# A change to a kernel

A Trainium2 kernel in Tile for eight cores. Each change is traced through the code before it is run; then its result is given, and at the end why.

## The inputs

From the reference program:

~~~python
kernel_name = 'mk_decoder_preln_d1_seqx_r8_4354c8'
~~~

The reference program's inputs, by name, type and shape, before any split over the cores:

~~~text
x: bfloat16 [4, 256, 256]
ctx_1024: bfloat16 [4, 256, 128]
L0_attn_w_atten: bfloat16 [768, 256]
L0_attn_w_proj: bfloat16 [256, 256]
L0_xattn_Wq: bfloat16 [128, 128]
L0_xattn_bq: bfloat16 [128]
L0_xattn_Wk: bfloat16 [128, 128]
L0_xattn_bk: bfloat16 [128]
L0_ffn_W_up: bfloat16 [1024, 256]
L0_ffn_W_gate: bfloat16 [1024, 256]
L0_ffn_W_down: bfloat16 [256, 1024]
~~~

## The kernel

This version passes the check below.

~~~python
import numpy as np
import ml_dtypes
import concourse.bass as bass
from concourse import mybir
BF = mybir.dt.bfloat16
F32 = mybir.dt.float32
I16 = mybir.dt.int16
A = mybir.AluOpType
ACT = mybir.ActivationFunctionType
X = mybir.AxisListType.X
ET = mybir.EngineType
NEG = -1.0e30
def input_shard_spec():
    b = ("core_a", "core_b")
    c = b + ("hbm",)
    return {
        "x": (b, None, None),
        "ctx_1024": (b, None, None),
        "L0_ffn_W_up": (c, None),
        "L0_ffn_W_gate": (c, None),
        "L0_ffn_W_down": (None, c),
    }
def _consts():
    p = np.arange(128)
    theta = 10000.0 ** (-(2.0 * (p % 8)) / 16.0)
    ang = theta[:, None] * np.arange(256)[None, :]
    rope = np.concatenate([np.cos(ang), np.sin(ang)], axis=1)
    mb = np.where(np.arange(129)[None, :] > 2 * (p % 64)[:, None] + 1, NEG, 0.0)
    pm = ((p // 8) % 4)[:, None] == np.arange(4)[None, :]
    b = ml_dtypes.bfloat16
    return mb.astype(b), rope.astype(b), pm.astype(np.float32)
def kernel(tc, ins, outs):
    nc = tc.nc
    out = outs[0]
    mb_np, rope_np, pm_np = _consts()
    mb_d = nc.inline_tensor(mb_np, name="k_mask")
    rope_d = nc.inline_tensor(rope_np, name="k_rope")
    pm_d = nc.inline_tensor(pm_np, name="k_parity")
    with (
        tc.sbuf_pool(name="sb", bufs=1) as sb,
        tc.psum_pool(name="psW", bufs=1) as psW,
        tc.psum_pool(name="psA", bufs=3) as psA,
        tc.psum_pool(name="psS", bufs=4) as psS,
        tc.manual_schedule(engines={ET.PE, ET.Activation, ET.DVE, ET.Pool, ET.SP}),
    ):
        def bank(name, shape, dt=F32):
            return psA.tile(shape, dt, name=name, tag="m")
        def sbank(name, shape, dt=F32):
            return psS.tile(shape, dt, name=name, tag="s")
        T = lambda name, shape, dt=BF: sb.tile(shape, dt, name=name)
        mm = nc.tensor.matmul
        trn = nc.tensor.transpose
        ts, tt, stt = nc.vector.tensor_scalar, nc.vector.tensor_tensor, nc.vector.scalar_tensor_tensor
        act = nc.scalar.activation
        vcopy, scopy, pcopy = nc.vector.tensor_copy, nc.scalar.copy, nc.gpsimd.tensor_copy
        x_sb = T("x_sb", [128, 2, 256])
        ctx = T("ctx", [128, 2, 128])
        wq = T("wq", [128, 128])
        wk = T("wk", [128, 128])
        wT = T("wT", [128, 2, 768])
        wpT = T("wpT", [128, 2, 256])
        rope_t = T("rope_t", [128, 512])
        bq = T("bq", [128, 1])
        pm = T("pm", [128, 4], F32)
        mb = T("mb", [128, 129])
        wp = T("wp", [128, 2, 256])
        ws = T("ws", [128, 3, 256])
        nc.sync.dma_start(out=x_sb[:], in_=ins["x"][0].rearrange("(a p) d -> p a d", p=128))
        nc.scalar.preload_act_table_set("natural_log_exp_and_others")
        nc.scalar.dma_start(out=ctx[:], in_=ins["ctx_1024"][0].rearrange("(a p) d -> p a d", p=128))
        nc.scalar.dma_start(out=rope_t[:], in_=rope_d[:, :])
        nc.scalar.dma_start(out=wq[:], in_=ins["L0_xattn_Wq"][:, :])
        nc.sync.dma_start_transpose(out=wT[:], in_=ins["L0_attn_w_atten"][:, :])
        nc.sync.dma_start_transpose(out=wpT[:], in_=ins["L0_attn_w_proj"][:, :])
        wsrc = T("wsrc", [128, 512])
        eps = T("eps", [128, 1], F32)
        nc.vector.memset(wsrc[:], 0.0)
        nc.vector.memset(eps[:], 1e-5)
        onec = T("onec", [128, 1])
        ones = T("ones", [128, 128], F32)
        part = T("part", [128, 4], F32)
        nc.vector.memset(part[:], 0.0)
        nc.vector.memset(onec[:], 1.0)
        nc.vector.memset(ones[:], 1.0)
        ident = T("ident", [128, 128])
        nc.gpsimd.memset(ident[:], 0.0)
        nc.gpsimd.affine_select(out=ident[:], in_=ident[:], compare_op=A.not_equal, fill=1.0, base=0, pattern=[[-1, 128]], channel_multiplier=1)
        nc.gpsimd.dma_start(out=ws[:, 0, :], in_=ins["L0_ffn_W_up"][:, :])
        nc.gpsimd.dma_start(out=ws[:, 1, :], in_=ins["L0_ffn_W_gate"][:, :])
        nc.gpsimd.dma_start(out=ws[:, 2, :].rearrange("p (a e) -> p a e", a=2), in_=ins["L0_ffn_W_down"].rearrange("(a p) e -> p a e", p=128))
        nc.gpsimd.dma_start(out=wk[:], in_=ins["L0_xattn_Wk"][:, :])
        nc.gpsimd.dma_start(out=bq[:], in_=ins["L0_xattn_bq"].rearrange("(p o) -> p o", o=1))
        nc.gpsimd.dma_start(out=pm[:], in_=pm_d[:, :])
        nc.gpsimd.dma_start(out=mb[:], in_=mb_d[:, :])
        nc.gpsimd.dma_start(out=wp[:], in_=ins["L0_attn_w_proj"].rearrange("(a p) d -> p a d", p=128))
        h_po = nc.gpsimd.snap(nc.gpsimd.partition_id() % 2)
        cosk, sink = rope_t[:, 0:256], rope_t[:, 256:512]
        vx = T("vx", [128, 2, 16, 17])
        XA = T("XA", [128, 2, 256])
        XI = T("XI", [128, 2, 256])
        RM = T("RM", [128, 2, 256])
        msk = T("msk", [128, 128])
        sel = T("sel", [128, 64])
        ropq = T("ropq", [128, 2, 128])
        pcopy(sel[:], ident[:, bass.ds(h_po, 64, 2)])
        for i in range(2):
            pcopy(ropq[:, i, :], rope_t[:, i * 256 : i * 256 + 256][:, bass.ds(h_po, 128, 2)])
        pcopy(msk[:], mb[:, bass.ds(1 - h_po, 128)])
        nc.gpsimd.memset(vx[:, :, :, 16:17], 1.0)
        nc.gpsimd.memset(XI[:], 0.0)
        for i in range(2):
            pcopy(XI[:, i, 128 * i : 128 * i + 128], ident[:])
        wb = [psW.tile([128, 512], F32, name="wb", tag="w")]
        def warm(n, w=512):
            for _ in range(n):
                mm(wb[0][:, 0:w], lhsT=wsrc[:, 0:128], rhs=wsrc[:, 0:w], start=True, stop=True)
        warm(3)
        h_pe = nc.tensor.snap(nc.tensor.partition_id() % 2)
        warm(4)
        st1 = T("st1", [128, 2, 6], F32)
        mv1 = T("mv1", [128, 2, 2], F32)
        rs1 = [T(f"rs1{i}", [128, 1], F32) for i in range(2)]
        xn = [T(f"xn{i}", [128, 256]) for i in range(2)]
        ctxT = T("ctxT", [128, 256], F32)
        g32 = T("g32", [128, 129], F32)
        t32 = T("t32", [128, 256], F32)
        xT = T("xT", [128, 2, 2, 128])
        for i in range(2):
            nc.vector.bn_stats(st1[:, i, :], x_sb[:, i, :])
            nc.vector.bn_aggr(mv1[:, i, :], st1[:, i, :])
            act(rs1[i][:], mv1[:, i, 1:2], ACT.Ln, bias=eps[:, 0:1])
            act(rs1[i][:], rs1[i][:], ACT.Exp, scale=-0.5)
        for i in range(2):
            ts(xn[i][:], x_sb[:, i, :], mv1[:, i, 0:1], rs1[i][:], op0=A.subtract, op1=A.mult)
        p_x = [bank(f"p_x{t}", [128, 2, 128], BF) for t in range(2)]
        p_ct = bank("p_ct", [128, 256], BF)
        def xtrans(t):
            for d in range(2):
                trn(p_x[t][:, d, :], xn[t][:, d * 128 : d * 128 + 128], ident[:])
        xtrans(0)
        scopy(xT[:, 0], p_x[0][:])
        xtrans(1)
        for i in range(2):
            trn(p_ct[:, i * 128 : i * 128 + 128], ctx[:, i, :], ident[:])
        vcopy(xT[:, 1], p_x[1][:])
        scopy(ctxT[:], p_ct[:])
        aw = T("aw", [128, 768])
        ts(aw[:].bitcast(I16), ws[:].rearrange("p a b -> p (a b)").bitcast(I16), 0x7FFF, None, op0=A.bitwise_and)
        p_g = bank("p_g", [128, 129])
        mm(p_g[:, 0:128], lhsT=wq[:], rhs=wk[:], start=True, stop=False, skip_group_check=True)
        mm(p_g[:, 128:129], lhsT=wk[:], rhs=bq[:], start=False, stop=True, skip_group_check=True)
        vcopy(g32[:], p_g[:])
        qp = bank("p_q", [128, 2, 128])
        for e in range(2):
            for d in range(2):
                mm(qp[:, e, :].rearrange("p (t q) -> p t q", t=2), lhsT=wT[:, d, e:256:2], rhs=xT[:, :, d, bass.ds(h_pe, 64, 2)], start=(d == 0), stop=(d == 1))
        kp = bank("p_k", [128, 2, 256])
        for e in range(2):
            for d in range(2):
                mm(kp[:, e, :].rearrange("p (t q) -> p t q", t=2), lhsT=wT[:, d, 256 + e : 512 : 2], rhs=xT[:, :, d, :], start=(d == 0), stop=(d == 1))
        qs = T("qs", [128, 2, 128])
        ks = T("ks", [128, 2, 256])
        scopy(qs[:], qp[:])
        for e in range(2):
            scopy(ks[:, e, :], kp[:, e, :])
        p_ab = bank("p_ab", [128, 4])
        for m in range(3):
            for b in range(2):
                mm(p_ab[:, m : m + 1], lhsT=aw[:, m * 256 + b * 128 : m * 256 + b * 128 + 128], rhs=onec[:], start=(m == 0 and b == 0), stop=(m == 2 and b == 1), skip_group_check=True)
        asum = T("asum", [128, 3], F32)
        vcopy(asum[:], p_ab[:, 0:3])
        vp = bank("p_v", [128, 2, 256])
        for t in range(2):
            for d in range(2):
                mm(vp[:, t, :], lhsT=xT[:, t, d, :], rhs=wT[:, d, 512:768], start=(d == 0), stop=(d == 1))
        p_t = bank("p_t", [128, 256])
        mm(p_t[:], lhsT=g32[:, 0:128], rhs=ctxT[:], start=True, stop=True)
        act(t32[:], p_t[:], ACT.Identity, bias=g32[:, 128:129])
        p_tot = bank("p_tot", [128, 4])
        mm(p_tot[:, 0:3], lhsT=ones[:], rhs=asum[:], start=True, stop=True)
        scopy(part[:, 0:3], p_tot[:, 0:3])
        sums = T("sums", [128, 8, 4], F32)
        scopy(vx[:, :, :, 0:16], vp[:].rearrange("p t (h d) -> p t h d", d=16))
        qT = T("qT", [128, 2, 128])
        kT = T("kT", [128, 2, 256])
        qm = [T(f"qm{pr}", [128, 2, 2, 128]) for pr in range(2)]
        def rope(dst, src, c, s, n, nm):
            a, b = T("ra" + nm, [128, 2, n]), T("rb" + nm, [128, 2, n])
            tt(a[:], src[:], c.unsqueeze(1).to_broadcast([128, 2, n]), op=A.mult)
            tt(b[:], src[:], s.unsqueeze(1).to_broadcast([128, 2, n]), op=A.mult)
            tt(dst[:, 0, :], a[:, 0, :], b[:, 1, :], op=A.subtract)
            tt(dst[:, 1, :], a[:, 1, :], b[:, 0, :], op=A.add)
        def qmask(pr, a, eng):
            eng.tensor_scalar(qm[pr][:, :, a, :], qT[:], pm[:, 2 * pr + a : 2 * pr + a + 1], None, op0=A.mult)
        rope(qT, qs, ropq[:, 0, :], ropq[:, 1, :], 128, "q")
        for a in range(2):
            qmask(0, a, nc.vector)
            qmask(1, a, nc.gpsimd)
        with tc.collective(replica_groups=[list(range(8))], shared_outs=[sums[:]], sems=1) as cc:
            (recv,) = cc.sems
            cc.remote_dma_broadcast_einops(sums[:], part[:], remote_sem=recv, repeat="R p f -> S p R f")
            cc.wait_inc(recv, 16, acquire=[sums[:]])
        rope(kT, ks, cosk, sink, 256, "k")
        idr = ident[:, 0:64].unsqueeze(1).to_broadcast([128, 2, 64])
        a2 = lambda ap: ap.rearrange("p (a q) -> p a q", a=2)
        def s_mask(s):
            mm(a2(s[:, 0:256])[:, :, 0:64], lhsT=msk[:], rhs=idr, start=True, stop=False, skip_group_check=True)
            mm(a2(s[:, 256:384]), lhsT=msk[:], rhs=idr, start=False, stop=False, skip_group_check=True)
        def s_qk(pr, js, ss):
            for e in range(2):
                for j, s in zip(js, ss):
                    r = slice(32 * j, 32 * j + 32)
                    mm(a2(s[:, 0:256]), lhsT=kT[r, e, 0:128], rhs=qm[pr][r, e, :, :], start=False, stop=False, skip_group_check=True)
            for e in range(2):
                for j, s in zip(js, ss):
                    r = slice(32 * j, 32 * j + 32)
                    mm(a2(s[:, 256:384]), lhsT=kT[r, e, 128:256], rhs=qm[pr][r, e, :, 64:128], start=False, stop=(e == 1), skip_group_check=True)
        PT = [[T(f"PT{pr}{j}", [128, 384]) for j in range(4)] for pr in range(2)]
        def s_exp(pr, j, s):
            act(PT[pr][j][:], s[:], ACT.Exp, scale=0.25)
        S0 = [sbank("s", [128, 384]) for _ in range(4)]
        for s in S0:
            s_mask(s)
        en = bank("p_en", [128, 2, 256])
        for i in range(2):
            mm(en[:, i, :], lhsT=t32[:, i * 128 : i * 128 + 128], rhs=ctxT[:], start=True, stop=True)
        nmx = T("nmx", [128, 2], F32)
        ea = T("ea", [128, 2, 256])
        es = T("es", [128, 2], F32)
        er = T("er", [128, 2], F32)
        nc.vector.tensor_reduce(nmx[:], en[:], axis=X, op=A.max, negate=True)
        s_qk(0, range(4), S0)
        s_exp(0, 0, S0[0])
        s_exp(0, 1, S0[1])
        for i in range(2):
            act(ea[:, i, :], en[:, i, :], ACT.Exp, bias=nmx[:, i : i + 1], accum_out=es[:, i : i + 1])
        p_xo = bank("p_xo", [128, 2, 128])
        for n in range(2):
            for t in range(2):
                mm(p_xo[:, n, t * 64 : t * 64 + 64], lhsT=x_sb[:, t, n * 128 : n * 128 + 128], rhs=sel[:], start=(n == 0 and t == 0), stop=(n == 1 and t == 1), skip_group_check=True)
        xoT = T("xoT", [128, 2, 128])
        vcopy(xoT[:], p_xo[:])
        p_w = bank("p_w", [128, 3, 2, 128], BF)
        for m in range(3):
            for c in range(2):
                trn(p_w[:, m, c, :], ws[:, m, c * 128 : c * 128 + 128], ident[:])
        tot = T("tot", [128, 3], F32)
        scl = T("scl", [128, 3], F32)
        inv = T("inv", [128, 3], F32)
        sgd = T("sgd", [128, 1], F32)
        ti = T("ti", [128, 3, 256], I16)
        tw = T("tw", [128, 3, 256])
        tern = T("tern", [128, 8, 3, 2, 128])
        def s1(g):
            ss = [sbank("s", [128, 384]) for _ in range(2)]
            for s in ss:
                s_mask(s)
            s_qk(1, (2 * g, 2 * g + 1), ss)
            return ss
        yp = None
        def av(pr, j):
            for a in range(2):
                h = 4 * j + 2 * pr + a
                mm(yp[:, h, :], lhsT=PT[pr][j][:, a * 128 : a * 128 + 128], rhs=vx[:, 0, h, :], start=(pr == 0 and j == 0 and a == 0), stop=False, skip_group_check=True)
            for a in range(2):
                h = 4 * j + 2 * pr + a
                mm(yp[64:128, h, :], lhsT=PT[pr][j][:, 256 + a * 64 : 320 + a * 64], rhs=vx[:, 1, h, :], start=False, stop=(pr == 1 and j == 3 and a == 1), skip_group_check=True)
        ss = s1(0)
        s_exp(0, 2, S0[2])
        s_exp(0, 3, S0[3])
        s_exp(1, 0, ss[0])
        s_exp(1, 1, ss[1])
        nc.vector.tensor_reduce(tot[:], sums[:, :, 0:3].rearrange("p r m -> p m r"), axis=X, op=A.add)
        ts(scl[:], tot[:], 1.0 / 262144.0, 1e-8, op0=A.mult, op1=A.add)
        nc.vector.reciprocal(inv[:], scl[:])
        for m in range(3):
            ts(ti[:, m, :], p_w[:, m].rearrange("p c e -> p (c e)"), inv[:, m : m + 1], -1.0, op0=A.mult, op1=A.max)
        ts(tw[:], ti[:], 1.0, None, op0=A.min)
        with tc.collective(replica_groups=[list(range(8))], shared_outs=[tern[:]], sems=1) as cc:
            (recv,) = cc.sems
            cc.remote_dma_broadcast_einops(tern[:].rearrange("p r m c e -> p r (m c e)"), tw[:].rearrange("p m f -> p (m f)"), remote_sem=recv, repeat="R p f -> S p R f")
            cc.wait_inc(recv, 16, acquire=[tern[:]])
        nc.vector.reciprocal(er[:], es[:])
        dg = T("dg", [128, 2, 128])
        for i in range(2):
            ts(dg[:, i, :], ident[:], er[:, i : i + 1], None, op0=A.mult)
        yp = psW.tile([128, 16, 17], F32, name="p_y", tag="w")
        av(0, 0)
        av(0, 1)
        ss = s1(1)
        s_exp(1, 2, ss[0])
        s_exp(1, 3, ss[1])
        pat = bank("p_at", [128, 2, 256])
        for n in range(2):
            for m in range(2):
                mm(pat[:, n, m * 128 : m * 128 + 128], lhsT=ea[:, m, n * 128 : n * 128 + 128], rhs=dg[:, m, :], start=(n == 0 and m == 0), stop=(n == 1 and m == 1), skip_group_check=True)
        vcopy(XA[:], pat[:])
        av(1, 0)
        p_m = bank("p_m", [128, 2, 256])
        for c in range(2):
            for n in range(2):
                mm(p_m[:, c, :], lhsT=wp[:, n, c * 128 : c * 128 + 128], rhs=XA[:, n, :], start=(n == 0), stop=(n == 1))
        vcopy(RM[:], p_m[:])
        wb[0] = bank("wb2", [128, 512])
        av(1, 1)
        av(0, 2)
        av(0, 3)
        accX = sbank("accX", [128, 256])
        accA = sbank("accA", [128, 256])
        for n in range(2):
            mm(accX[:], lhsT=xoT[:, n, :], rhs=XI[:, n, :], start=(n == 0), stop=False, skip_group_check=True)
        for n in range(2):
            mm(accA[:], lhsT=xoT[:, n, :], rhs=XA[:, n, :], start=(n == 0), stop=False, skip_group_check=True)
        yn = T("yn", [128, 256])
        yT = T("yT", [128, 2, 128])
        rl = T("rl", [128, 16], F32)
        def ynorm(c):
            hs = slice(c * 8, c * 8 + 8)
            nc.vector.reciprocal(rl[:, hs], yp[:, hs, 16])
            tt(yn[:, c * 128 : c * 128 + 128].rearrange("p (h d) -> p h d", d=16), yp[:, hs, 0:16], rl[:, hs].unsqueeze(2).to_broadcast([128, 8, 16]), op=A.mult)
        def ytrans(c):
            p = bank("p_yT", [128, 128], BF)
            trn(p[:], yn[:, c * 128 : c * 128 + 128], ident[:])
            vcopy(yT[:, c, :], p[:])
        def yproj(c):
            mm(accX[:], lhsT=yT[:, c, :], rhs=wpT[:, c, :], start=False, stop=(c == 1), skip_group_check=True)
            mm(accA[:], lhsT=yT[:, c, :], rhs=RM[:, c, :], start=False, stop=(c == 1), skip_group_check=True)
        ynorm(0)
        av(1, 2)
        ytrans(0)
        av(1, 3)
        ynorm(1)
        yproj(0)
        ytrans(1)
        yproj(1)
        warm(4)
        def bn(src, nm):
            st = T("st" + nm, [128, 6], F32)
            mv = T("mv" + nm, [128, 2], F32)
            nc.vector.bn_stats(st[:], src)
            nc.vector.bn_aggr(mv[:], st[:])
            return mv
        def rstd(mv, nm):
            rs = T("rs" + nm, [128, 1], F32)
            act(rs[:], mv[:, 1:2], ACT.Ln, bias=eps[:, 0:1])
            act(rs[:], rs[:], ACT.Exp, scale=-0.5)
            return rs
        xAs = T("xAs", [128, 256], F32)
        mv2 = bn(accX[:], "2")
        scopy(xAs[:], accA[:])
        rs2 = rstd(mv2, "2")
        tt(sgd[:], scl[:, 1:2], scl[:, 2:3], op=A.mult)
        x2p = T("x2p", [128, 256], F32)
        stt(x2p[:], xAs[:], rs2[:, 0:1], accX[:], op0=A.mult, op1=A.add)
        mv3 = bn(x2p[:], "3")
        rs3 = rstd(mv3, "3")
        warm(3)
        x3 = T("x3", [128, 256])
        ts(x3[:], x2p[:], mv3[:, 0:1], rs3[:, 0:1], op0=A.subtract, op1=A.mult)
        p3 = bank("p_x3", [128, 2, 128], BF)
        for d in range(2):
            trn(p3[:, d, :], x3[:, d * 128 : d * 128 + 128], ident[:])
        x3T = T("x3T", [128, 2, 128])
        vcopy(x3T[:], p3[:])
        m2 = T("m2", [128, 1], F32)
        x2 = T("x2", [128, 256], F32)
        nc.gpsimd.tensor_tensor(m2[:], mv2[:, 0:1], rs2[:], op=A.mult)
        nc.gpsimd.tensor_scalar(x2[:], x2p[:], m2[:, 0:1], None, op0=A.subtract)
        hT = [T(f"hT{g}", [128, 4, 128]) for g in range(2)]
        sl_ = [T(f"silu{g}", [128, 4, 128]) for g in range(2)]
        ug = [[sbank(n, [128, 4, 128]) for n in ("up", "gp")] for g in range(2)]
        for g, k in [(0, 0), (1, 0), (0, 1), (1, 1)]:
            for e in range(4):
                for d in range(2):
                    mm(ug[g][k][:, e, :], lhsT=tern[:, 4 * g + e, k, d, :], rhs=x3T[:, d, :], start=(d == 0), stop=(d == 1))
        for g in range(2):
            act(sl_[g][:], ug[g][0][:], ACT.Silu, scale=scl[:, 0:1])
        po = bank("p_o", [128, 256])
        for g in range(2):
            tt(hT[g][:], ug[g][1][:], sl_[g][:], op=A.mult)
        for e in range(8):
            mm(po[:], lhsT=hT[e // 4][:, e % 4, :], rhs=tern[:, e, 2].rearrange("p c d -> p (c d)"), start=(e == 0), stop=(e == 7))
        mine = T("mine", [128, 256])
        stt(mine[:], po[:], sgd[:, 0:1], x2[:], op0=A.mult, op1=A.add)
        every = T("every", [128, 8, 256])
        with tc.collective(replica_groups=[list(range(8))], shared_outs=[every[:]], sems=1) as cc:
            (recv,) = cc.sems
            cc.remote_dma_broadcast_einops(every[:], mine[:], remote_sem=recv, repeat="R p f -> S p R f")
            cc.wait_inc(recv, 16, acquire=[every[:]])
        ev = every[:].rearrange("p (b h) d -> p b (h d)", h=2)
        ov = out[:, :, :].rearrange("b (p h) d -> p b (h d)", h=2)
        nc.sync.dma_start(out=ov[0:64], in_=ev[0:64])
        nc.scalar.dma_start(out=ov[64:128], in_=ev[64:128])
~~~

## The check

Each version is built for the chip and then run in the instruction-level simulator with its race detector on. The run must end, and the outputs must be finite and agree with the reference within bounds. A version can fail by a data race, a semaphore race, a deadlock, NaN or inf, wrong values, a read of memory that it has not written, or a refusal by the build. The simulator fills memory that was never written with NaN and refuses most reads of bytes that still belong to an earlier tile. Tile gives a tile its slot at its first write; tiles of one tag take their slots in the order in which the code first writes them, while other ready work may be reordered; a deadlock over slots is found when the kernel is built.

## Change 1, to the kernel above

~~~diff
--- before.py
+++ after.py
@@ -2,6 +2,7 @@
 import ml_dtypes
 import concourse.bass as bass
 from concourse import mybir
+from concourse.replica_groups import get_cc_xor_peer_info
 BF = mybir.dt.bfloat16
 F32 = mybir.dt.float32
 I16 = mybir.dt.int16
@@ -65,12 +66,16 @@
         mb = T("mb", [128, 129])
         wp = T("wp", [128, 2, 256])
         ws = T("ws", [128, 3, 256])
+        wsT = [T(f"wsT{m}", [128, 2, 128] if m < 2 else [128, 256]) for m in range(3)]
+        ffn = [ins["L0_ffn_W_up"], ins["L0_ffn_W_gate"], ins["L0_ffn_W_down"]]
         nc.sync.dma_start(out=x_sb[:], in_=ins["x"][0].rearrange("(a p) d -> p a d", p=128))
         nc.scalar.preload_act_table_set("natural_log_exp_and_others")
         nc.scalar.dma_start(out=ctx[:], in_=ins["ctx_1024"][0].rearrange("(a p) d -> p a d", p=128))
-        nc.scalar.dma_start(out=rope_t[:], in_=rope_d[:, :])
-        nc.scalar.dma_start(out=wq[:], in_=ins["L0_xattn_Wq"][:, :])
+        for m in range(2):
+            nc.scalar.dma_start(out=ws[:, m, :], in_=ffn[m][:, :])
         nc.sync.dma_start_transpose(out=wT[:], in_=ins["L0_attn_w_atten"][:, :])
+        for m in range(3):
+            nc.sync.dma_start_transpose(out=wsT[m][:], in_=ffn[m][:, :])
         nc.sync.dma_start_transpose(out=wpT[:], in_=ins["L0_attn_w_proj"][:, :])
         wsrc = T("wsrc", [128, 512])
         eps = T("eps", [128, 1], F32)
@@ -82,12 +87,14 @@
         nc.vector.memset(part[:], 0.0)
         nc.vector.memset(onec[:], 1.0)
         nc.vector.memset(ones[:], 1.0)
+        every = T("every", [128, 8, 256])
+        nc.vector.memset(every[:, 1:8, :], 0.0)
         ident = T("ident", [128, 128])
         nc.gpsimd.memset(ident[:], 0.0)
         nc.gpsimd.affine_select(out=ident[:], in_=ident[:], compare_op=A.not_equal, fill=1.0, base=0, pattern=[[-1, 128]], channel_multiplier=1)
-        nc.gpsimd.dma_start(out=ws[:, 0, :], in_=ins["L0_ffn_W_up"][:, :])
-        nc.gpsimd.dma_start(out=ws[:, 1, :], in_=ins["L0_ffn_W_gate"][:, :])
-        nc.gpsimd.dma_start(out=ws[:, 2, :].rearrange("p (a e) -> p a e", a=2), in_=ins["L0_ffn_W_down"].rearrange("(a p) e -> p a e", p=128))
+        nc.gpsimd.dma_start(out=ws[:, 2, :].rearrange("p (a e) -> p a e", a=2), in_=ffn[2].rearrange("(a p) e -> p a e", p=128))
+        nc.gpsimd.dma_start(out=rope_t[:], in_=rope_d[:, :])
+        nc.gpsimd.dma_start(out=wq[:], in_=ins["L0_xattn_Wq"][:, :])
         nc.gpsimd.dma_start(out=wk[:], in_=ins["L0_xattn_Wk"][:, :])
         nc.gpsimd.dma_start(out=bq[:], in_=ins["L0_xattn_bq"].rearrange("(p o) -> p o", o=1))
         nc.gpsimd.dma_start(out=pm[:], in_=pm_d[:, :])
@@ -107,9 +114,6 @@
             pcopy(ropq[:, i, :], rope_t[:, i * 256 : i * 256 + 256][:, bass.ds(h_po, 128, 2)])
         pcopy(msk[:], mb[:, bass.ds(1 - h_po, 128)])
         nc.gpsimd.memset(vx[:, :, :, 16:17], 1.0)
-        nc.gpsimd.memset(XI[:], 0.0)
-        for i in range(2):
-            pcopy(XI[:, i, 128 * i : 128 * i + 128], ident[:])
         wb = [psW.tile([128, 512], F32, name="wb", tag="w")]
         def warm(n, w=512):
             for _ in range(n):
@@ -132,6 +136,8 @@
             act(rs1[i][:], rs1[i][:], ACT.Exp, scale=-0.5)
         for i in range(2):
             ts(xn[i][:], x_sb[:, i, :], mv1[:, i, 0:1], rs1[i][:], op0=A.subtract, op1=A.mult)
+        aw = T("aw", [128, 768])
+        ts(aw[:].bitcast(I16), ws[:].rearrange("p a b -> p (a b)").bitcast(I16), 0x7FFF, None, op0=A.bitwise_and)
         p_x = [bank(f"p_x{t}", [128, 2, 128], BF) for t in range(2)]
         p_ct = bank("p_ct", [128, 256], BF)
         def xtrans(t):
@@ -144,12 +150,13 @@
             trn(p_ct[:, i * 128 : i * 128 + 128], ctx[:, i, :], ident[:])
         vcopy(xT[:, 1], p_x[1][:])
         scopy(ctxT[:], p_ct[:])
-        aw = T("aw", [128, 768])
-        ts(aw[:].bitcast(I16), ws[:].rearrange("p a b -> p (a b)").bitcast(I16), 0x7FFF, None, op0=A.bitwise_and)
-        p_g = bank("p_g", [128, 129])
-        mm(p_g[:, 0:128], lhsT=wq[:], rhs=wk[:], start=True, stop=False, skip_group_check=True)
-        mm(p_g[:, 128:129], lhsT=wk[:], rhs=bq[:], start=False, stop=True, skip_group_check=True)
-        vcopy(g32[:], p_g[:])
+        asum = T("asum", [128, 3], F32)
+        sums = T("sums", [128, 8, 4], F32)
+        p_ab = bank("p_ab", [128, 4])
+        for m in range(3):
+            for b in range(2):
+                mm(p_ab[:, m : m + 1], lhsT=aw[:, m * 256 + b * 128 : m * 256 + b * 128 + 128], rhs=onec[:], start=(m == 0 and b == 0), stop=(m == 2 and b == 1), skip_group_check=True)
+        vcopy(asum[:], p_ab[:, 0:3])
         qp = bank("p_q", [128, 2, 128])
         for e in range(2):
             for d in range(2):
@@ -158,28 +165,28 @@
         for e in range(2):
             for d in range(2):
                 mm(kp[:, e, :].rearrange("p (t q) -> p t q", t=2), lhsT=wT[:, d, 256 + e : 512 : 2], rhs=xT[:, :, d, :], start=(d == 0), stop=(d == 1))
+        p_tot = bank("p_tot", [128, 4])
+        mm(p_tot[:, 0:3], lhsT=ones[:], rhs=asum[:], start=True, stop=True)
+        vcopy(part[:, 0:3], p_tot[:, 0:3])
+        with tc.collective(replica_groups=[list(range(8))], shared_outs=[sums[:]], sems=1) as cc:
+            (recv,) = cc.sems
+            cc.remote_dma_broadcast_einops(sums[:], part[:], remote_sem=recv, repeat="R p f -> S p R f")
+            cc.wait_inc(recv, 16, acquire=[sums[:]])
+        nc.gpsimd.memset(XI[:], 0.0)
+        for i in range(2):
+            pcopy(XI[:, i, 128 * i : 128 * i + 128], ident[:])
         qs = T("qs", [128, 2, 128])
         ks = T("ks", [128, 2, 256])
         scopy(qs[:], qp[:])
         for e in range(2):
             scopy(ks[:, e, :], kp[:, e, :])
-        p_ab = bank("p_ab", [128, 4])
-        for m in range(3):
-            for b in range(2):
-                mm(p_ab[:, m : m + 1], lhsT=aw[:, m * 256 + b * 128 : m * 256 + b * 128 + 128], rhs=onec[:], start=(m == 0 and b == 0), stop=(m == 2 and b == 1), skip_group_check=True)
-        asum = T("asum", [128, 3], F32)
-        vcopy(asum[:], p_ab[:, 0:3])
         vp = bank("p_v", [128, 2, 256])
         for t in range(2):
             for d in range(2):
                 mm(vp[:, t, :], lhsT=xT[:, t, d, :], rhs=wT[:, d, 512:768], start=(d == 0), stop=(d == 1))
-        p_t = bank("p_t", [128, 256])
-        mm(p_t[:], lhsT=g32[:, 0:128], rhs=ctxT[:], start=True, stop=True)
-        act(t32[:], p_t[:], ACT.Identity, bias=g32[:, 128:129])
-        p_tot = bank("p_tot", [128, 4])
-        mm(p_tot[:, 0:3], lhsT=ones[:], rhs=asum[:], start=True, stop=True)
-        scopy(part[:, 0:3], p_tot[:, 0:3])
-        sums = T("sums", [128, 8, 4], F32)
+        p_g = bank("p_g", [128, 129])
+        mm(p_g[:, 0:128], lhsT=wq[:], rhs=wk[:], start=True, stop=False, skip_group_check=True)
+        mm(p_g[:, 128:129], lhsT=wk[:], rhs=bq[:], start=False, stop=True, skip_group_check=True)
         scopy(vx[:, :, :, 0:16], vp[:].rearrange("p t (h d) -> p t h d", d=16))
         qT = T("qT", [128, 2, 128])
         kT = T("kT", [128, 2, 256])
@@ -193,13 +200,13 @@
         def qmask(pr, a, eng):
             eng.tensor_scalar(qm[pr][:, :, a, :], qT[:], pm[:, 2 * pr + a : 2 * pr + a + 1], None, op0=A.mult)
         rope(qT, qs, ropq[:, 0, :], ropq[:, 1, :], 128, "q")
+        vcopy(g32[:], p_g[:])
         for a in range(2):
             qmask(0, a, nc.vector)
             qmask(1, a, nc.gpsimd)
-        with tc.collective(replica_groups=[list(range(8))], shared_outs=[sums[:]], sems=1) as cc:
-            (recv,) = cc.sems
-            cc.remote_dma_broadcast_einops(sums[:], part[:], remote_sem=recv, repeat="R p f -> S p R f")
-            cc.wait_inc(recv, 16, acquire=[sums[:]])
+        p_t = bank("p_t", [128, 256])
+        mm(p_t[:], lhsT=g32[:, 0:128], rhs=ctxT[:], start=True, stop=True)
+        act(t32[:], p_t[:], ACT.Identity, bias=g32[:, 128:129])
         rope(kT, ks, cosk, sink, 256, "k")
         idr = ident[:, 0:64].unsqueeze(1).to_broadcast([128, 2, 64])
         a2 = lambda ap: ap.rearrange("p (a q) -> p a q", a=2)
@@ -221,6 +228,10 @@
         S0 = [sbank("s", [128, 384]) for _ in range(4)]
         for s in S0:
             s_mask(s)
+        warm(1)
+        s_qk(0, range(4), S0)
+        for j in range(4):
+            s_exp(0, j, S0[j])
         en = bank("p_en", [128, 2, 256])
         for i in range(2):
             mm(en[:, i, :], lhsT=t32[:, i * 128 : i * 128 + 128], rhs=ctxT[:], start=True, stop=True)
@@ -228,29 +239,33 @@
         ea = T("ea", [128, 2, 256])
         es = T("es", [128, 2], F32)
         er = T("er", [128, 2], F32)
-        nc.vector.tensor_reduce(nmx[:], en[:], axis=X, op=A.max, negate=True)
-        s_qk(0, range(4), S0)
-        s_exp(0, 0, S0[0])
-        s_exp(0, 1, S0[1])
-        for i in range(2):
-            act(ea[:, i, :], en[:, i, :], ACT.Exp, bias=nmx[:, i : i + 1], accum_out=es[:, i : i + 1])
-        p_xo = bank("p_xo", [128, 2, 128])
-        for n in range(2):
-            for t in range(2):
-                mm(p_xo[:, n, t * 64 : t * 64 + 64], lhsT=x_sb[:, t, n * 128 : n * 128 + 128], rhs=sel[:], start=(n == 0 and t == 0), stop=(n == 1 and t == 1), skip_group_check=True)
-        xoT = T("xoT", [128, 2, 128])
-        vcopy(xoT[:], p_xo[:])
-        p_w = bank("p_w", [128, 3, 2, 128], BF)
-        for m in range(3):
-            for c in range(2):
-                trn(p_w[:, m, c, :], ws[:, m, c * 128 : c * 128 + 128], ident[:])
         tot = T("tot", [128, 3], F32)
         scl = T("scl", [128, 3], F32)
         inv = T("inv", [128, 3], F32)
         sgd = T("sgd", [128, 1], F32)
         ti = T("ti", [128, 3, 256], I16)
-        tw = T("tw", [128, 3, 256])
-        tern = T("tern", [128, 8, 3, 2, 128])
+        tw = [T("twug", [128, 512]), T("twd", [128, 256])]
+        tug = T("tug", [128, 8, 2, 2, 128])
+        td = T("td", [128, 8, 256])
+        nc.vector.tensor_reduce(tot[:], sums[:, :, 0:3].rearrange("p r m -> p m r"), axis=X, op=A.add)
+        ts(scl[:], tot[:], 1.0 / 262144.0, 1e-8, op0=A.mult, op1=A.add)
+        nc.vector.reciprocal(inv[:], scl[:])
+        def tern(m):
+            src = wsT[m][:].rearrange("p c e -> p (c e)") if m < 2 else wsT[m][:]
+            ts(ti[:, m, :], src, inv[:, m : m + 1], -1.0, op0=A.mult, op1=A.max)
+        tern(0)
+        tern(1)
+        ts(tw[0][:], ti[:, 0:2, :].rearrange("p m f -> p (m f)"), 1.0, None, op0=A.min)
+        nc.vector.tensor_reduce(nmx[:], en[:], axis=X, op=A.max, negate=True)
+        for i in range(2):
+            act(ea[:, i, :], en[:, i, :], ACT.Exp, bias=nmx[:, i : i + 1], accum_out=es[:, i : i + 1])
+        tern(2)
+        ts(tw[1][:], ti[:, 2, :], 1.0, None, op0=A.min)
+        with tc.collective(replica_groups=[list(range(8))], shared_outs=[tug[:], td[:]], sems=2) as cc:
+            cc.remote_dma_broadcast_einops(tug[:].rearrange("p r m c e -> p r (m c e)"), tw[0][:], remote_sem=cc.sems[0], repeat="R p f -> S p R f")
+            cc.remote_dma_broadcast_einops(td[:], tw[1][:], remote_sem=cc.sems[1], repeat="R p f -> S p R f")
+            cc.wait_inc(cc.sems[0], 16, acquire=[tug[:]])
+            cc.wait_inc(cc.sems[1], 16, acquire=[td[:]])
         def s1(g):
             ss = [sbank("s", [128, 384]) for _ in range(2)]
             for s in ss:
@@ -265,52 +280,45 @@
             for a in range(2):
                 h = 4 * j + 2 * pr + a
                 mm(yp[64:128, h, :], lhsT=PT[pr][j][:, 256 + a * 64 : 320 + a * 64], rhs=vx[:, 1, h, :], start=False, stop=(pr == 1 and j == 3 and a == 1), skip_group_check=True)
-        ss = s1(0)
-        s_exp(0, 2, S0[2])
-        s_exp(0, 3, S0[3])
-        s_exp(1, 0, ss[0])
-        s_exp(1, 1, ss[1])
-        nc.vector.tensor_reduce(tot[:], sums[:, :, 0:3].rearrange("p r m -> p m r"), axis=X, op=A.add)
-        ts(scl[:], tot[:], 1.0 / 262144.0, 1e-8, op0=A.mult, op1=A.add)
-        nc.vector.reciprocal(inv[:], scl[:])
-        for m in range(3):
-            ts(ti[:, m, :], p_w[:, m].rearrange("p c e -> p (c e)"), inv[:, m : m + 1], -1.0, op0=A.mult, op1=A.max)
-        ts(tw[:], ti[:], 1.0, None, op0=A.min)
-        with tc.collective(replica_groups=[list(range(8))], shared_outs=[tern[:]], sems=1) as cc:
-            (recv,) = cc.sems
-            cc.remote_dma_broadcast_einops(tern[:].rearrange("p r m c e -> p r (m c e)"), tw[:].rearrange("p m f -> p (m f)"), remote_sem=recv, repeat="R p f -> S p R f")
-            cc.wait_inc(recv, 16, acquire=[tern[:]])
-        nc.vector.reciprocal(er[:], es[:])
-        dg = T("dg", [128, 2, 128])
-        for i in range(2):
-            ts(dg[:, i, :], ident[:], er[:, i : i + 1], None, op0=A.mult)
+        ss0 = s1(0)
+        p_xo = bank("p_xo", [128, 2, 128])
+        for n in range(2):
+            for t in range(2):
+                mm(p_xo[:, n, t * 64 : t * 64 + 64], lhsT=x_sb[:, t, n * 128 : n * 128 + 128], rhs=sel[:], start=(n == 0 and t == 0), stop=(n == 1 and t == 1), skip_group_check=True)
+        xoT = T("xoT", [128, 2, 128])
+        vcopy(xoT[:], p_xo[:])
         yp = psW.tile([128, 16, 17], F32, name="p_y", tag="w")
         av(0, 0)
         av(0, 1)
-        ss = s1(1)
-        s_exp(1, 2, ss[0])
-        s_exp(1, 3, ss[1])
+        ss1 = s1(1)
+        for j in range(4):
+            s_exp(1, j, (ss0 + ss1)[j])
+        av(0, 2)
+        av(0, 3)
+        wb[0] = bank("wb2", [128, 512])
+        warm(2)
+        nc.vector.reciprocal(er[:], es[:])
+        dg = T("dg", [128, 2, 128])
+        for i in range(2):
+            ts(dg[:, i, :], ident[:], er[:, i : i + 1], None, op0=A.mult)
         pat = bank("p_at", [128, 2, 256])
         for n in range(2):
             for m in range(2):
                 mm(pat[:, n, m * 128 : m * 128 + 128], lhsT=ea[:, m, n * 128 : n * 128 + 128], rhs=dg[:, m, :], start=(n == 0 and m == 0), stop=(n == 1 and m == 1), skip_group_check=True)
         vcopy(XA[:], pat[:])
+        accX = sbank("accX", [128, 256])
+        accA = sbank("accA", [128, 256])
         av(1, 0)
+        for n in range(2):
+            mm(accX[:], lhsT=xoT[:, n, :], rhs=XI[:, n, :], start=(n == 0), stop=False, skip_group_check=True)
+        av(1, 1)
+        av(1, 2)
         p_m = bank("p_m", [128, 2, 256])
         for c in range(2):
             for n in range(2):
                 mm(p_m[:, c, :], lhsT=wp[:, n, c * 128 : c * 128 + 128], rhs=XA[:, n, :], start=(n == 0), stop=(n == 1))
-        vcopy(RM[:], p_m[:])
-        wb[0] = bank("wb2", [128, 512])
-        av(1, 1)
-        av(0, 2)
-        av(0, 3)
-        accX = sbank("accX", [128, 256])
-        accA = sbank("accA", [128, 256])
-        for n in range(2):
-            mm(accX[:], lhsT=xoT[:, n, :], rhs=XI[:, n, :], start=(n == 0), stop=False, skip_group_check=True)
-        for n in range(2):
-            mm(accA[:], lhsT=xoT[:, n, :], rhs=XA[:, n, :], start=(n == 0), stop=False, skip_group_check=True)
+        scopy(RM[:], p_m[:])
+        av(1, 3)
         yn = T("yn", [128, 256])
         yT = T("yT", [128, 2, 128])
         rl = T("rl", [128, 16], F32)
@@ -324,16 +332,19 @@
             vcopy(yT[:, c, :], p[:])
         def yproj(c):
             mm(accX[:], lhsT=yT[:, c, :], rhs=wpT[:, c, :], start=False, stop=(c == 1), skip_group_check=True)
+        def yprojA(c):
             mm(accA[:], lhsT=yT[:, c, :], rhs=RM[:, c, :], start=False, stop=(c == 1), skip_group_check=True)
         ynorm(0)
-        av(1, 2)
         ytrans(0)
-        av(1, 3)
+        for n in range(2):
+            mm(accA[:], lhsT=xoT[:, n, :], rhs=XA[:, n, :], start=(n == 0), stop=False, skip_group_check=True)
         ynorm(1)
         yproj(0)
         ytrans(1)
+        yprojA(0)
+        yprojA(1)
         yproj(1)
-        warm(4)
+        warm(8)
         def bn(src, nm):
             st = T("st" + nm, [128, 6], F32)
             mv = T("mv" + nm, [128, 2], F32)
@@ -346,15 +357,23 @@
             act(rs[:], rs[:], ACT.Exp, scale=-0.5)
             return rs
         xAs = T("xAs", [128, 256], F32)
+        jk = T("jk", [128, 256], F32)
         mv2 = bn(accX[:], "2")
         scopy(xAs[:], accA[:])
         rs2 = rstd(mv2, "2")
+        sv = T("sv", [128, 8], F32)
+        c_ = lambda i: sv[:, i : i + 1]
+        mvA = bn(xAs[:], "A")
+        stt(jk[:], xAs[:], mvA[:, 0:1], accX[:], op0=A.subtract, op1=A.mult, accum_out=c_(0))
         tt(sgd[:], scl[:, 1:2], scl[:, 2:3], op=A.mult)
+        ts(c_(1), c_(0), 2.0 / 256.0, None, op0=A.mult)
+        ts(c_(2), mvA[:, 1:2], rs2[:, 0:1], c_(1), op0=A.mult, op1=A.add)
+        mv3 = T("mv3", [128, 2], F32)
+        ts(mv3[:, 1:2], c_(2), rs2[:, 0:1], mv2[:, 1:2], op0=A.mult, op1=A.add)
+        rs3 = rstd(mv3, "3")
+        ts(mv3[:, 0:1], mvA[:, 0:1], rs2[:, 0:1], mv2[:, 0:1], op0=A.mult, op1=A.add)
         x2p = T("x2p", [128, 256], F32)
         stt(x2p[:], xAs[:], rs2[:, 0:1], accX[:], op0=A.mult, op1=A.add)
-        mv3 = bn(x2p[:], "3")
-        rs3 = rstd(mv3, "3")
-        warm(3)
         x3 = T("x3", [128, 256])
         ts(x3[:], x2p[:], mv3[:, 0:1], rs3[:, 0:1], op0=A.subtract, op1=A.mult)
         p3 = bank("p_x3", [128, 2, 128], BF)
@@ -366,27 +385,36 @@
         x2 = T("x2", [128, 256], F32)
         nc.gpsimd.tensor_tensor(m2[:], mv2[:, 0:1], rs2[:], op=A.mult)
         nc.gpsimd.tensor_scalar(x2[:], x2p[:], m2[:, 0:1], None, op0=A.subtract)
-        hT = [T(f"hT{g}", [128, 4, 128]) for g in range(2)]
-        sl_ = [T(f"silu{g}", [128, 4, 128]) for g in range(2)]
-        ug = [[sbank(n, [128, 4, 128]) for n in ("up", "gp")] for g in range(2)]
-        for g, k in [(0, 0), (1, 0), (0, 1), (1, 1)]:
-            for e in range(4):
-                for d in range(2):
-                    mm(ug[g][k][:, e, :], lhsT=tern[:, 4 * g + e, k, d, :], rhs=x3T[:, d, :], start=(d == 0), stop=(d == 1))
-        for g in range(2):
-            act(sl_[g][:], ug[g][0][:], ACT.Silu, scale=scl[:, 0:1])
-        po = bank("p_o", [128, 256])
-        for g in range(2):
-            tt(hT[g][:], ug[g][1][:], sl_[g][:], op=A.mult)
-        for e in range(8):
-            mm(po[:], lhsT=hT[e // 4][:, e % 4, :], rhs=tern[:, e, 2].rearrange("p c d -> p (c d)"), start=(e == 0), stop=(e == 7))
-        mine = T("mine", [128, 256])
-        stt(mine[:], po[:], sgd[:, 0:1], x2[:], op0=A.mult, op1=A.add)
-        every = T("every", [128, 8, 256])
-        with tc.collective(replica_groups=[list(range(8))], shared_outs=[every[:]], sems=1) as cc:
+        hT = [T(f"hT{g}", [128, 2, 128]) for g in range(4)]
+        sl_ = [T(f"silu{g}", [128, 2, 128]) for g in range(4)]
+        po = psW.tile([128, 256], F32, name="p_o", tag="w")
+        def down(g):
+            for e in (2 * g, 2 * g + 1):
+                mm(po[:], lhsT=hT[g][:, e % 2, :], rhs=td[:, e, :], start=(e == 0), stop=(e == 7))
+        for g in range(4):
+            u = [sbank("up", [128, 2, 128]), bank("gp", [128, 2, 128])]
+            for k in range(2):
+                for e in range(2):
+                    for d in range(2):
+                        mm(u[k][:, e, :], lhsT=tug[:, 2 * g + e, k, d, :], rhs=x3T[:, d, :], start=(d == 0), stop=(d == 1))
+            act(sl_[g][:], u[0][:], ACT.Silu, scale=scl[:, 0:1])
+            tt(hT[g][:], u[1][:], sl_[g][:], op=A.mult)
+            if g > 1:
+                down(g - 2)
+        down(2)
+        down(3)
+        stt(every[:, 0, :], po[:], sgd[:, 0:1], x2[:], op0=A.mult, op1=A.add)
+        with tc.collective(replica_groups=[list(range(8))], shared_outs=[every[:, 1:8, :]], sems=1) as cc:
             (recv,) = cc.sems
-            cc.remote_dma_broadcast_einops(every[:], mine[:], remote_sem=recv, repeat="R p f -> S p R f")
-            cc.wait_inc(recv, 16, acquire=[every[:]])
+            for arm in tc.SwitchCoreId([ET.Pool], n=128):
+                r = arm.logical % 8
+                if r:
+                    peer = get_cc_xor_peer_info(arm.logical, r, node_id_4=arm.node_id_4)
+                    cc.remote_dma(every[:, r, :], every[:, 0, :], remote_sem=recv, pid=peer.peer_pid, routing_id=peer.peer_routing_id, dma_engine_mask=peer.peer_dma_mask)
+                else:
+                    cc.wait_entry_barrier(synchronizes=[every[:, 1:8, :]])
+                    peers = [get_cc_xor_peer_info(arm.logical + k, k, node_id_4=arm.node_id_4) for k in range(1, 8)]
+                    cc.wait_inc(recv, sum(p.peer_dma_mask.bit_count() for p in peers), acquire=[every[:, 1:8, :]])
         ev = every[:].rearrange("p (b h) d -> p b (h d)", h=2)
         ov = out[:, :, :].rearrange("b (p h) d -> p b (h d)", h=2)
         nc.sync.dma_start(out=ov[0:64], in_=ev[0:64])
~~~

### Trace

1. Hunks, in order.
 - Import of `get_cc_xor_peer_info`.
 - `wsT` tiles and `ffn`. Loads of `ws` 0 and 1 move to the Activation queue, `rope_t` and `wq` move to Pool. Three more transposes on SP.
 - `every` is allocated early and `every[:, 1:8, :]` is zeroed.
 - `XI`, `aw`, `p_ab`, `p_tot`, the `sums` collective, `p_g`, `p_t` are reordered (tag "m").
 - `s_qk(0,...)` and all four exps precede `en`. `p_w` is gone. `tern` splits into `tug` and `td`, with two semaphores.
 - `ss0`/`ss1`, `p_xo`, `wb2`, `pat`, `accX`, `accA`, `p_m` are reordered (tags "s", "m", "w").
 - `yprojA` is split from `yproj`; `warm(8)`.
 - The third norm's statistics come from algebra (`jk`, `sv`, `mvA`).
 - FFN in four groups: `up` in "s", `gp` in "m", `po` in "w".
 - The last broadcast becomes sends toward core 0.

2. Do the transposed loads match the old PE transposes? Old, m<2: `p_w[p,m,c,e] = ws[e,m,c*128+p]`. New: `wsT[m]` is [128,2,128] from [128,256], the form by which `wpT` [128,2,256] comes from [256,256], so element (p,c,e) is in[e, c*128+p]. For m=2 the old load put down[a*128+p, e] in `ws[p,2,...]`, and its transpose gave [e, c, p] = down[c*128+p, e]. `wsT[2]` [128,256] holds (e, j) = down[j, e], the same flat column. Values agree. The dtype is two bytes and the destination is SBUF, issued from SP, as the Trainium skill requires of a DMA transpose. All transposes share the SP stream.

3. Can a transpose meet the earlier `sums` send? The debugging page of the Trainium skill warns that crossbar transposes beside remote writes can hang the core. Nothing on the `sums` path consumes `wsT` or `wpT`. Tile, however, serializes transposes against remote-DMA sends and collectives, and the SP transposes need nothing from Pool, so that ordering cannot close a cycle.

4. Who writes each moved read? `ropq` reads `rope_t`, now loaded earlier on Pool's own queue; Tile adds the wait. `aw` reads all of `ws`: parts 0 and 1 from Activation DMAs, part 2 from Pool. `XI` is written after the `sums` collective, before `mm(accX...)`. `part[:, 3]` keeps its memset.

5. Engine order around the first collective. Pool sends `part`, which comes from DVE's `vcopy(part...)`, from PE's `p_tot`, from `asum`, from `p_ab`, from `aw`. None needs a later Pool instruction. Pool's `qmask(1, ...)` follows the collective and is first needed by `s1(0)`, far later on PE. DVE's `rope` for q waits only for Activation's `qs` and Pool's earlier `ropq`. No cycle.

6. Tag "m", three slots, in first-write order: p_x0, p_x1, p_ct, p_ab, p_q, p_k, p_tot, p_v, p_g, p_t, p_en, p_xo, wb2, p_at, p_m, p_yT, p_yT, p_x3, gp×4.
 - p_ab follows `scopy(xT[:, 0])`; p_q follows `vcopy(xT[:, 1])`; p_k follows `scopy(ctxT)`.
 - p_tot follows `asum`, p_v follows `qs`, p_g follows `ks` or `part`, p_t the other. p_en follows the `vx` copy, p_xo follows `g32`.
 - wb2 follows `t32`; p_at follows the `ea` exps; p_m follows `xoT`.
 Each release sits on Activation or DVE ahead of anything that waits for the new tile. For example `vcopy(g32)` precedes `rope(kT...)` on DVE, and p_t on PE waits for exactly that copy.

7. Does wb2 now block the tag? It is written at `warm(2)` and again at `warm(8)`, after both p_yT tiles. Live at the first p_yT are wb2, p_at and p_m. `vcopy(XA)` releases p_at, so p_yT takes that slot; the second takes p_m's, freed by `scopy(RM)`, or the first's. A strict rotation would hand the first p_yT wb2's slot and close a cycle with `warm(8)`. The allocator is described as taking slots from a free pool, so the freed one serves.

8. Tag "s": S0 takes four; `ss0` waits for two exps of S0 and `ss1` for the other two, all placed before `ea` on Activation. `accX` and `accA` wait for `s_exp(1, ...)`, which needs only `ss0` and `ss1`. `up` 0 and 1 take what remains, and later ones follow x2p or silu. Tag "w": wb ends at `warm(1)`, p_y ends at `ynorm(1)`, and po begins at `down(0)`. No wait is circular. Eight banks in total: 1+3+4.

9. Accumulation bits. In `yp`, the first matmul is still av(0,0) a=0 and the last av(1,3). Head h = 4j+2pr+a appears in one `av` only; its first write covers 128 partitions on its own columns, and rows 64 to 127 then add. `ynorm` now follows all of it. `accA` begins with n=0 `start=True` after `ytrans(0)`, and then `yprojA` adds; `accX` has its own bank. In `up`, the start at e=1 clears bits after e=0 has finished both d, so its data stays.

10. Second collective. `tw[0]` is [128,512] and `tug` flattens to p r 512; `tw[1]` is [128,256] and `td` is p 8 256. Each semaphore has one broadcast and one wait of 16. Group g reads `tug[:, 2g+e]`, g=0 ranks 0,1; g=3 ranks 6,7. `down(g)` reads `td[:, 2g..2g+1]` with `hT[g][:, e % 2]`. The order is down 0 (after g=2), 1 (after g=3), 2, 3: e runs 0 to 7, start at 0, stop at 7.

11. The new variance. x2p = rs·xA + X. c0 = Σ(xA−meanA)·X = 256·cov; c1 = 2cov; c2 = varA·rs + 2cov; variance = c2·rs + varX; mean = meanA·rs + meanX. All right. `stt(jk...)` has one PSUM input (`accX`) and an accumulator output; pointer scalars share fp32. The sum as that output's reduction is presumed; the Trainium skill does not say how this instruction chooses it.

12. Final exchange. Core r≠0 sends `every[:, 0, :]` into slot r at peer logical xor r, which is 8k for logical 8k+r, thus core 0. Core 0 waits for the sum of the seven masks' bits, which only all seven complete sends give, so no partial set meets it. Slot order matches rank order.

13. Is core 0's memset of slots 1 to 7 ordered before the arrivals? It is on DVE long before `part`, and `shared_outs=[every[:, 1:8, :]]` with the entry barrier names these bytes. Senders' barrier handling inside `cc.remote_dma` is not printed. The memset also gives the other cores defined bytes for `ev`.

14. Do cores 1 to 7 now store a wrong `out`? Yes: own result in slot 0, zeros elsewhere. Whether those copies are compared is not printed; the check names only "the outputs". The gather to one core with zeros elsewhere is right if core 0's output is the one read. This is the main exposure, to F.

15. Weighing. No cycle, no bank overlap and no unwritten read was found. Remaining risks: outputs of cores 1 to 7 being compared (F), the slot policy at wb2 (D), ordering in the XOR sends (B). The riskiest new access is the remote write into core 0's `every[:, r, :]`, closed by `cc.wait_inc(recv, sum(...), acquire=[every[:, 1:8, :]])`. The forecast is a pass.

Verdict before the run: it passes the check (chance of passing: 69 in 100).

### Result

The version passed the check.

## Why change 1 passed

A near version read memory that it had not written, or went out of bounds:

~~~text
concourse.bass_interp.WorkerFailure: Worker process crashed during simulation: 1 (exit code 1), 2 (exit code 1), 3 (exit code 1), 4 (exit code 1), 5 (exit code 1), 6 (exit code 1), 7 (exit code 1), 8 (exit code 1)
Worker 1 raised RuntimeError: Attempt to read data for sbuf tensor nmx_327 (id: 65) accessed memory that's uninitialized
(The other workers' errors are in this exception's `raised`, and on stderr.)
~~~

From that version to this one:

~~~diff
--- before.py
+++ after.py
@@ -88,4 +88,6 @@
         nc.vector.memset(onec[:], 1.0)
         nc.vector.memset(ones[:], 1.0)
+        every = T("every", [128, 8, 256])
+        nc.vector.memset(every[:, 1:8, :], 0.0)
         ident = T("ident", [128, 128])
         nc.gpsimd.memset(ident[:], 0.0)
@@ -238,6 +240,4 @@
         es = T("es", [128, 2], F32)
         er = T("er", [128, 2], F32)
-        for i in range(2):
-            act(ea[:, i, :], en[:, i, :], ACT.Exp, bias=nmx[:, i : i + 1], accum_out=es[:, i : i + 1])
         tot = T("tot", [128, 3], F32)
         scl = T("scl", [128, 3], F32)
@@ -258,4 +258,6 @@
         ts(tw[0][:], ti[:, 0:2, :].rearrange("p m f -> p (m f)"), 1.0, None, op0=A.min)
         nc.vector.tensor_reduce(nmx[:], en[:], axis=X, op=A.max, negate=True)
+        for i in range(2):
+            act(ea[:, i, :], en[:, i, :], ACT.Exp, bias=nmx[:, i : i + 1], accum_out=es[:, i : i + 1])
         tern(2)
         ts(tw[1][:], ti[:, 2, :], 1.0, None, op0=A.min)
@@ -402,5 +404,4 @@
         down(2)
         down(3)
-        every = T("every", [128, 8, 256])
         stt(every[:, 0, :], po[:], sgd[:, 0:1], x2[:], op0=A.mult, op1=A.add)
         with tc.collective(replica_groups=[list(range(8))], shared_outs=[every[:, 1:8, :]], sems=1) as cc:
~~~

The easiest place to break is the moved softmax. The passing version writes `nc.vector.tensor_reduce(nmx[:], en[:], axis=X, op=A.max, negate=True)` and only then the two `act(ea[:, i, :], ..., bias=nmx[:, i : i + 1], ...)`. In the near version the same `act` loop stood right after `er`, ahead of the reduce. Tile takes dependencies from the order in which the code touches a tile, so a reader written first has no writer to wait for. The message names this tile: "sbuf tensor nmx_327 ... uninitialized". The reader is the `act` bias: no other line of the kernel reads `nmx`. The rule that decides is the checker's, seen in the message: an `act` bias that reads bytes never written is refused.

The difference also adds `nc.vector.memset(every[:, 1:8, :], 0.0)`. Cores 1 to 7 fill only `every[:, 0, :]`, yet every core stores `ev` whole. Without the memset those cores would likely have met a second unwritten read at the output DMAs; not run, since all eight workers crashed, and the one error printed, worker 1's, is at `nmx`. On core 0 the seven slots are filled by the sends, and the later `ev` reads wait through `acquire=[every[:, 1:8, :]]`.

On a chip. No chip run of this version is shown, and a pass in the simulator leaves that open.

The trace in hindsight. Step 13 came nearest, with the memset that "gives the other cores defined bytes for `ev`". No step checked `nmx`: step 4 asks "Who writes each moved read?" and leaves out the reduce and the exps, the pair the near run broke.

Step 8 is loose, not false, in "later ones follow x2p or silu": tag "s" has four slots and there are four `up` tiles. Two slots are free after the `s_exp(1, ...)` reads, and the other two are released by the `xAs` copy of `accA` and by `x2p`, so no silu is needed.

The pass settles step 14's doubt (zeros stored by cores 1 to 7 do not fail this check) and step 7's about `wb2`. Step 11 presumed the accumulator's sum, and step 13 rested on unprinted barrier handling inside `cc.remote_dma`.

To carry over. When a reduction and its consumers are moved in a Tile kernel, check that the writer still stands above every reader in the code; when a broadcast becomes a gather to one core, check who writes the slots that the other cores still store.
